# A change to a kernel

A Trainium2 kernel in Tile. Each change is traced through the code before it is run; then its result is given, and at the end why.

## The inputs

From the reference program:

~~~python
kernel_name = 'mk_adj_preln_d4_adj_512_fc15c1'
~~~

The reference program's inputs, by name, type and shape:

~~~text
x: float32 [64, 256, 512]
adj: float32 [64, 256, 256]
L0_gnn_W: float32 [512, 512]
L0_gnn_a: float32 [1024, 1]
L1_gnn_kernel: float32 [512, 512]
L1_gnn_bias: float32 [512]
L2_gnn_kernel: float32 [512, 512]
L3_gnn_W: float32 [512, 1024]
~~~

## The kernel

This version passes the check below.

~~~python
import math
from contextlib import ExitStack
import concourse.bass as bass
import concourse.tile as tile
from concourse import mybir
from concourse._compat import with_exitstack
from concourse.masks import make_identity
F32 = mybir.dt.float32
AF = mybir.ActivationFunctionType
ALU = mybir.AluOpType
AX = mybir.AxisListType
P = 128
EPS_LN = 1e-5
EPS_DEG = 1e-6
ALPHA = 0.2
NEG_INF = -9000000000000000.0
HOP = 0.25
APART = 12.0
STRETCH = 1.1
SPARE = 0.3
A11, A12, A22, S1, S2, S4, S3 = range(7)
B11, B21, B22, T1, T2, T3, T4N = range(7)
class Op:
    def __init__(self, eng, us, fn, tiles, due, urgent):
        self.eng, self.us, self.fn, self.tiles = eng, us, fn, tiles
        self.due, self.urgent = due, urgent
        self.deps, self.heirs = set(), set()
class Plan:
    def __init__(self):
        self.ops, self.writer, self.readers = [], {}, {}
    def add(self, eng, us, fn, reads, writes, tiles, due, urgent):
        if eng not in ("PE", "DMA"):
            us *= STRETCH
        op = Op(eng, us, fn, tiles, due, urgent)
        for k in reads:
            op.deps |= self.writer.get(k, set())
        for k in writes:
            op.deps |= self.writer.get(k, set()) | self.readers.get(k, set())
        for k in reads:
            self.readers.setdefault(k, set()).add(op)
        for k in writes:
            self.writer[k] = {op}
            self.readers[k] = set()
        self.ops.append(op)
        return op
    def place(self, buffers):
        for i, op in enumerate(self.ops):
            op.at, op.waits, op.ready = i, len(op.deps), 0.0
            for d in op.deps:
                d.heirs.add(op)
            for t in op.tiles:
                t.uses += 1
        for op in reversed(self.ops):
            for h in op.heirs:
                op.due = min(op.due, h.due - (HOP if h.eng != op.eng else 0.0))
            op.due -= op.us
        free = {op.eng: 0.0 for op in self.ops}
        waiting = {e: [op for op in self.ops if op.eng == e and not op.waits] for e in free}
        slots = {tag: [0.0] * n for tag, n in buffers.items()}
        def buffers_for(op):
            at, got = 0.0, {}
            for t in op.tiles:
                for t in [t] + t.partners:
                    if t.slot is None and t not in got:
                        held = [k for u, k in got.items() if u.tag == t.tag]
                        best = min(
                            (s, k) for k, s in enumerate(slots[t.tag] + [math.inf])
                            if k not in held
                        )
                        if best[0] == math.inf:
                            return None
                        at, got[t] = max(at, best[0] + HOP), best[1]
            return (at if got else 0.0), got
        for _ in self.ops:
            choice = None
            for eng, ops in waiting.items():
                here = None
                for op in ops:
                    got = buffers_for(op)
                    if got is None:
                        continue
                    ready = max(op.ready, got[0])
                    spare = SPARE if eng == "PE" else 0.0
                    rank = (max(free[eng], ready + spare), not op.urgent, op.due, op.at)
                    if here is None or rank < here[0]:
                        here = (rank, max(free[eng], ready), op, got[1])
                if here and (choice is None or (here[1], here[0]) < (choice[1], choice[0])):
                    choice = here
            assert choice, "no instruction can start"
            _, start, op, got = choice
            waiting[op.eng].remove(op)
            op.start, end = start, start + op.us
            free[op.eng] = start + op.us / 3 if op.eng == "DMA" else end
            for t, k in got.items():
                t.slot = k
                slots[t.tag][k] = math.inf
            for t in op.tiles:
                t.uses -= 1
                t.last = max(t.last, end)
                if not t.uses:
                    slots[t.tag][t.slot] = t.last
            for h in op.heirs:
                h.waits -= 1
                h.ready = max(h.ready, end + (HOP if h.eng != op.eng else 0.0))
                if not h.waits:
                    waiting[h.eng].append(h)
    def emit(self):
        for op in sorted(self.ops, key=lambda op: (op.start, op.at)):
            op.fn()
class Buffered:
    def __init__(self, shape, tag, name):
        self.shape, self.tag, self.name = shape, tag, name
        self.uses, self.slot, self.last, self.tile, self.partners = 0, None, 0.0, None, []
@with_exitstack
def kernel_body(
    ctx: ExitStack,
    tc: tile.TileContext,
    x: bass.AP,
    adj: bass.AP,
    w0: bass.AP,
    a0: bass.AP,
    w1: bass.AP,
    b1: bass.AP,
    w2: bass.AP,
    w3: bass.AP,
    out: bass.AP,
):
    nc = tc.nc
    B, N, F = x.shape
    O = w0.shape[1]
    NC = N // P
    FC = F // P
    FH = FC // 2
    OH = O // 2
    PSUM = bass.MemoryType.PSUM
    assert NC == 2
    const = ctx.enter_context(tc.tile_pool(name="const", bufs=1))
    sb = ctx.enter_context(tc.tile_pool(name="sb", bufs=1))
    ps = ctx.enter_context(tc.tile_pool(name="ps", bufs=1, space=PSUM))
    plan = Plan()
    class Tiles:
        def __init__(self, name, due):
            self.name, self.due, self.tiles = name, due, {}
        def declare(self, name, shape, pool=None, tag=None):
            tag = pool or tag or name
            self.tiles[name] = Buffered(shape, tag, f"{name}_{self.name}")
        def together(self, first, second):
            self.tiles[first].partners.append(self.tiles[second])
        def __getitem__(self, name):
            t = self.tiles[name]
            if t.tile is None:
                t.tile = (ps if t.tag == "ps" else sb).tile(
                    t.shape, F32, tag=f"{t.tag}{t.slot}", bufs=1, name=t.name
                )
            return t.tile
        def op(self, eng, us, fn, reads=(), writes=(), urgent=False):
            if eng == "DMA":
                us = 2.0 + us / 150.0
            named = [k.split(".")[0] for k in list(reads) + list(writes)]
            tiles = [self.tiles[n] for n in dict.fromkeys(named) if n in self.tiles]
            mine = lambda ks: [k if k[0] == "=" else (self.name, k) for k in ks]
            plan.add(eng, us, lambda: fn(self), mine(reads), mine(writes), tiles, self.due, urgent)
    ident = const.tile([P, P], F32, name="ident")
    eye = const.tile([P, NC, N], F32, name="eye")
    minus_half = const.tile([P, NC], F32, name="minus_half")
    bias = const.tile([P, O], F32, name="bias")
    wa = const.tile([P, 2, F], F32, name="wa")
    wb = [const.tile([P, 7, FH, OH], F32, name=f"wb{n}") for n in range(5)]
    def spread(to, col):
        nc.tensor.transpose(to, col.to_broadcast([P, P]), ident)
    def constants():
        op = Tiles("c", 0.0).op
        op("POOL", 0.6, lambda g: make_identity(nc, ident), (), ["=ident"])
        op("POOL", 0.1, lambda g: nc.gpsimd.memset(minus_half, -0.5), (), ["=half"])
        def put_eye(g):
            nc.gpsimd.memset(eye, 0.0)
            for c in range(NC):
                nc.gpsimd.tensor_copy(eye[:, c, c * P : (c + 1) * P], ident)
        op("POOL", 1.1, put_eye, ["=ident"], ["=eye"])
        op("DMA", 256, lambda g: nc.sync.dma_start(
            bias, b1.rearrange("(u o) -> u o", u=1).to_broadcast([P, O])), (), ["=bias"])
    def logit_weights():
        me = Tiles("l", 0.0)
        op, declare = me.op, me.declare
        declare("wa_col", [P, 2, FC])
        for k in range(FC):
            declare(f"w0{k}", [P, O], tag="junk")
            op("DMA", 256, lambda g, k=k: nc.sync.dma_start(
                g[f"w0{k}"], w0[k * P : (k + 1) * P, :]), (), [f"w0{k}"])
        for j in range(2):
            declare(f"a{j}", [P, O], tag="off")
            op("DMA", 256, lambda g, j=j: nc.sync.dma_start(
                g[f"a{j}"],
                a0[j * O : (j + 1) * O, :].rearrange("o u -> u o").to_broadcast([P, O])),
               (), [f"a{j}"])
        for k in range(FC):
            for j in range(2):
                declare(f"junk{j}{k}", [P, O], tag="junk")
                op("DVE", 0.77, lambda g, j=j, k=k: nc.vector.scalar_tensor_tensor(
                    g[f"junk{j}{k}"], g[f"w0{k}"], 1.0, g[f"a{j}"], ALU.mult, ALU.mult,
                    accum_out=g["wa_col"][:, j, k : k + 1]),
                   [f"w0{k}", f"a{j}"], [f"junk{j}{k}", f"wa_col.{j}"])
        for j in range(2):
            declare(f"pw{j}", [P, F], "ps")
            def go(g, j=j):
                for k in range(FC):
                    spread(g[f"pw{j}"][:, k * P : (k + 1) * P], g["wa_col"][:, j, k : k + 1])
            op("PE", 0.6, go, [f"wa_col.{j}", "=ident"], [f"pw{j}"])
            op("ACT", 0.59, lambda g, j=j: nc.scalar.copy(wa[:, j, :], g[f"pw{j}"]),
               [f"pw{j}"], [f"=wa{j}"])
    def weight_sums(op, n, b12):
        w = wb[n]
        key = lambda i: b12 if i is None else f"=wb{n}.{i}"
        part = lambda g, i: g[b12] if i is None else w[:, i]
        for to, i, j in ((T1, None, B11), (T2, B22, T1), (T3, B22, None), (T4N, B21, T2)):
            op("POOL", 1.28, lambda g, to=to, i=i, j=j: nc.gpsimd.tensor_tensor(
                w[:, to], part(g, i), part(g, j), ALU.subtract),
               [key(i), key(j)], [key(to)])
    def weight(n, w):
        me = Tiles(f"w{n}", 0.0)
        me.declare("b12", [P, FH, OH], tag="b12")
        for at, i, j in ((B11, 0, 0), (None, 0, 1), (B22, 1, 1), (B21, 1, 0)):
            block = w[i * FH * P : (i + 1) * FH * P, j * OH : (j + 1) * OH].rearrange(
                "(k p) o -> p k o", p=P
            )
            me.op("DMA", 256, lambda g, at=at, block=block: nc.sync.dma_start(
                g["b12"] if at is None else wb[n][:, at], block),
                  (), ["b12" if at is None else f"=wb{n}.{at}"])
        weight_sums(me.op, n, "b12")
    def last_weight():
        me = Tiles("w3", 0.0)
        op, declare = me.op, me.declare
        for n in range(2):
            declare(f"b12_{n}", [P, FH, OH], tag="b12")
        for c in range(O // P):
            j, o = divmod(c * P, OH)
            declare(f"w3n{c}", [P, 2 * F], tag="h")
            op("DMA", 512, lambda g, c=c: nc.sync.dma_start(
                g[f"w3n{c}"], w3[c * P : (c + 1) * P, :]), (), [f"w3n{c}"])
            for n in range(2):
                for i in range(NC):
                    pw = f"pw{c}{n}{i}"
                    declare(pw, [P, FH, P], "ps")
                    def go(g, c=c, n=n, i=i, pw=pw):
                        for k in range(FH):
                            f0 = n * F + (i * FH + k) * P
                            nc.tensor.transpose(
                                g[pw][:, k], g[f"w3n{c}"][:, f0 : f0 + P], ident
                            )
                    op("PE", 0.23, go, [f"w3n{c}", "=ident"], [pw])
                    at = (B21 if i else B11) if j == 0 else (B22 if i else None)
                    key = f"b12_{n}" if at is None else f"=wb{3 + n}.{at}"
                    op("ACT", 0.38, lambda g, n=n, at=at, o=o, pw=pw: nc.scalar.copy(
                        (g[f"b12_{n}"] if at is None else wb[3 + n][:, at])[:, :, o : o + P],
                        g[pw]), [pw], [key])
        for n in range(2):
            weight_sums(op, 3 + n, f"b12_{n}")
    def quarter(t, i, j):
        return t[:, i, j * OH : (j + 1) * OH]
    def graph(b):
        me = Tiles(str(b), APART * b)
        op, declare, together = me.op, me.declare, me.together
        XS = ["xs.00", "xs.01", "xs.10", "xs.11"]
        declare("xs", [P, NC, F])
        declare("a_nat", [P, NC, N])
        op("DMA", 512, lambda g: nc.sync.dma_start(
            g["xs"], x[b].rearrange("(c p) f -> p c f", p=P)), (), XS)
        op("DMA", 256, lambda g: nc.sync.dma_start(
            g["a_nat"], adj[b].rearrange("(c p) m -> p c m", p=P)), (), ["a_nat"])
        def norm(l, scale=None):
            st, mv, rs, nb, h = (f"{n}{l}" for n in ("stats", "mv", "rstd", "nb", "h"))
            declare(st, [P, NC, 6], tag="stats")
            declare(mv, [P, NC, 2], tag="mv")
            declare(rs, [P, NC], tag="rstd")
            declare(nb, [P, NC], tag="nb")
            declare(h, [P, NC, F], tag="h")
            for c in range(NC):
                op("DVE", 0.69, lambda g, c=c: nc.vector.bn_stats(g[st][:, c, :], g["xs"][:, c, :]),
                   XS[2 * c : 2 * c + 2], [f"{st}.{c}"])
                op("DVE", 0.18, lambda g, c=c: nc.vector.bn_aggr(g[mv][:, c, :], g[st][:, c, :]),
                   [f"{st}.{c}"], [f"{mv}.{c}"])
            op("POOL", 0.31, lambda g: nc.gpsimd.tensor_scalar_add(g[rs], g[mv][:, :, 1], EPS_LN),
               [f"{mv}.0", f"{mv}.1"], [rs])
            op("POOL", 0.72, lambda g: nc.gpsimd.tensor_tensor(g[rs], g[rs], minus_half, ALU.pow),
               [rs, "=half"], [rs])
            if scale is not None:
                op("DVE", 0.2, lambda g: nc.vector.tensor_tensor(g[rs], g[rs], g[scale], ALU.mult),
                   [rs, scale], [rs])
            op("DVE", 0.3, lambda g: nc.vector.scalar_tensor_tensor(
                g[nb], g[mv][:, :, 0], -1.0, g[rs], ALU.mult, ALU.mult),
               [f"{mv}.0", f"{mv}.1", rs], [nb])
            for c in range(NC):
                op("ACT", 0.81, lambda g, c=c: nc.scalar.activation(
                    g[h][:, c, :], g["xs"][:, c, :], AF.Relu, bias=g[nb][:, c : c + 1],
                    scale=g[rs][:, c : c + 1]), XS[2 * c : 2 * c + 2] + [nb, rs], [f"{h}.{c}"])
        def left_sums(lo, hi, xw, tag):
            declare(xw, [P, 7, FH, P], tag=tag)
            put = lambda *n: [f"{xw}.{i}" for i in n]
            op("ACT", 0.59, lambda g: nc.scalar.copy(
                g[xw][:, A12 : A22 + 1].rearrange("p h k n -> p k h n"),
                g[hi].rearrange("p k (h n) -> p k h n", h=NC)), [hi], put(A12, A22), urgent=True)
            op("ACT", 0.38, lambda g: nc.scalar.copy(g[xw][:, A11], g[lo][:, :, :P]),
               [lo], put(A11), urgent=True)
            op("DVE", 0.43, lambda g: nc.vector.tensor_tensor(
                g[xw][:, S1], g[lo][:, :, P:], g[xw][:, A22], ALU.add),
               [lo] + put(A22), put(S1), urgent=True)
            op("DVE", 0.43, lambda g: nc.vector.tensor_tensor(
                g[xw][:, S2], g[xw][:, S1], g[xw][:, A11], ALU.subtract),
               put(S1, A11), put(S2), urgent=True)
            for i, o in ((A22, S3), (A12, S4)):
                op("POOL", 0.85, lambda g, i=i, o=o: nc.gpsimd.tensor_tensor(
                    g[xw][:, o], g[xw][:, i], g[xw][:, S2], ALU.subtract),
                   put(i, S2), put(o), urgent=True)
        def aggregate(h, moving, l):
            for half in range(2):
                pt = f"pt{l}_{half}"
                declare(pt, [P, FH, N], "ps")
                def go(g, half=half, pt=pt):
                    for kk in range(FH):
                        k = half * FH + kk
                        for c in range(NC):
                            nc.tensor.matmul(
                                g[pt][:, kk, :],
                                lhsT=g[h][:, c, k * P : (k + 1) * P],
                                rhs=g[moving][:, c, :],
                                start=(c == 0),
                                stop=(c == NC - 1),
                            )
                op("PE", 1.73, go, [f"{h}.0", f"{h}.1", moving], [pt])
            together(f"pt{l}_0", f"pt{l}_1")
            left_sums(f"pt{l}_0", f"pt{l}_1", f"xw{l}", "xw")
        PLACE = {(0, 0): 0, (0, 1): 1, (1, 1): 2}
        def project(operands, l, keep, keep_us, total, last):
            kept = f"c{l}"
            declare(kept, [P, 3, OH], tag="c")
            for t in "zyv":
                declare(f"p{t}{l}", [P, OH], "ps")
            def product(bank, left, right, start):
                t = f"p{bank}{l}"
                ends = len(operands) * FH - 1
                def go(g):
                    for i, (xw, n_w) in enumerate(operands):
                        for k in range(FH):
                            at = i * FH + k
                            nc.tensor.matmul(
                                g[t],
                                lhsT=g[xw][:, left, k],
                                rhs=wb[n_w][:, right, k],
                                start=start and at == 0,
                                stop=at == ends,
                                skip_group_check=True,
                            )
                op("PE", 0.864 * len(operands), go,
                   [f"{xw}.{left}" for xw, _ in operands] + [f"=wb{n_w}.{right}" for _, n_w in operands]
                   + ([] if start else [t]), [t])
            def snap(bank, i, j):
                eng, fn = keep(i, j)
                at = PLACE[i, j]
                op(eng, keep_us, lambda g: fn(g, g[kept][:, at], g[f"p{bank}{l}"]),
                   [f"p{bank}{l}", "=bias"], [f"{kept}.{i}{j}"], urgent=True)
            def add(bank, i, j):
                at = PLACE[i, j]
                op("DVE", total[0], lambda g: total[1](g, i, g[kept][:, at], g[f"p{bank}{l}"]),
                   [f"p{bank}{l}", f"{kept}.{i}{j}"], [f"{kept}.{i}{j}"], urgent=True)
            product("z", A11, B11, True)
            snap("z", 0, 0)
            product("v", S1, T1, True)
            product("z", S2, T2, False)
            snap("z", 0, 1)
            product("y", A12, B21, True)
            add("y", 0, 0)
            product("z", S3, T3, False)
            snap("z", 1, 1)
            add("v", 1, 1)
            product("z", A22, T4N, False)
            last(f"pz{l}")
            product("v", S4, B22, False)
            add("v", 0, 1)
        def plain_keep(i, j):
            return "ACT", lambda g, to, block: nc.scalar.copy(to, block)
        plain_total = (0.43, lambda g, i, to, block: nc.vector.tensor_tensor(to, block, to, ALU.add))
        def both(t):
            return t[:, 0:2].rearrange("p a o -> p (a o)")
        def pieces(l):
            kept = f"c{l}"
            return (
                (1, "xs.10", lambda g: g[f"pz{l}"], [f"pz{l}"], lambda g: quarter(g["xs"], 1, 0), ["xs.10"], 256),
                (1, "xs.11", lambda g: g[kept][:, 2], [f"{kept}.11"], lambda g: quarter(g["xs"], 1, 1), ["xs.11"], 256),
                (0, "xs.0", lambda g: both(g[kept]), [f"{kept}.00", f"{kept}.01"], lambda g: g["xs"][:, 0, :], ["xs.00", "xs.01"], 512),
            )
        declare("pa", [P, NC, N], "ps")
        def transpose_a(g):
            for m in range(NC):
                for c in range(NC):
                    nc.tensor.transpose(
                        g["pa"][:, m, c * P : (c + 1) * P],
                        g["a_nat"][:, c, m * P : (m + 1) * P], ident
                    )
        op("PE", 0.45, transpose_a, ["a_nat", "=ident"], ["pa"])
        declare("aT", [P, NC, N])
        op("ACT", 0.59, lambda g: nc.scalar.copy(g["aT"], g["pa"]), ["pa"], ["aT"], urgent=True)
        declare("deg", [P, NC])
        declare("dh", [P, NC])
        declare("rdeg", [P, NC])
        norm(0)
        op("DVE", 0.67, lambda g: nc.vector.tensor_reduce(g["deg"], g["a_nat"], AX.X, ALU.add),
           ["a_nat"], ["deg"])
        op("POOL", 0.36, lambda g: nc.gpsimd.tensor_scalar_add(g["dh"], g["deg"], 1.0), ["deg"], ["dh"])
        op("POOL", 0.72, lambda g: nc.gpsimd.tensor_tensor(g["dh"], g["dh"], minus_half, ALU.pow),
           ["dh", "=half"], ["dh"])
        op("DVE", 0.18, lambda g: nc.vector.tensor_scalar_max(g["rdeg"], g["deg"], EPS_DEG),
           ["deg"], ["rdeg"])
        op("DVE", 0.18, lambda g: nc.vector.reciprocal(g["rdeg"], g["rdeg"]), ["rdeg"], ["rdeg"])
        declare("lg", [P, 2, NC])
        for j in range(2):
            for c in range(NC):
                declare(f"junk{j}{c}", [P, F], tag="junk")
                op("DVE", 0.77, lambda g, j=j, c=c: nc.vector.scalar_tensor_tensor(
                    g[f"junk{j}{c}"], g["h0"][:, c, :], 1.0, wa[:, j, :], ALU.mult, ALU.mult,
                    accum_out=g["lg"][:, j, c : c + 1]),
                   [f"h0.{c}", f"=wa{j}"], [f"junk{j}{c}", f"lg.{j}{c}"])
        declare("pl", [P, N], "ps")
        def spread_logits(g):
            for c in range(NC):
                spread(g["pl"][:, c * P : (c + 1) * P], g["lg"][:, 0, c : c + 1])
        op("PE", 0.23, spread_logits, ["lg.00", "lg.01", "=ident"], ["pl"])
        declare("e", [P, NC, N], tag="mva")
        for c in range(NC):
            op("ACT", 0.47, lambda g, c=c: nc.scalar.activation(
                g["e"][:, c, :], g["pl"], AF.Identity, bias=g["lg"][:, 1, c : c + 1]),
               ["pl", f"lg.1{c}"], [f"e.{c}"], urgent=True)
        E = ["e.0", "e.1"]
        declare("off", [P, NC, N])
        op("DVE", 0.48, lambda g: nc.vector.tensor_scalar(
            g["off"], g["aT"], 0.5, NEG_INF, ALU.is_le, ALU.mult), ["aT"], ["off"])
        op("DVE", 0.69, lambda g: nc.vector.scalar_tensor_tensor(
            g["e"], g["e"], ALPHA, g["e"], ALU.mult, ALU.max), E, E)
        op("DVE", 0.69, lambda g: nc.vector.scalar_tensor_tensor(
            g["e"], g["aT"], 0.5, g["e"], ALU.is_gt, ALU.mult), E + ["aT"], E)
        op("DVE", 0.69, lambda g: nc.vector.tensor_tensor(g["e"], g["e"], g["off"], ALU.add),
           E + ["off"], E)
        declare("top", [P, NC])
        op("DVE", 0.68, lambda g: nc.vector.tensor_reduce(g["top"], g["e"], AX.X, ALU.max, negate=True),
           E, ["top"])
        declare("den", [P, NC])
        for c in range(NC):
            op("ACT", 0.69, lambda g, c=c: nc.scalar.activation(
                g["e"][:, c, :], g["e"][:, c, :], AF.Exp, bias=g["top"][:, c : c + 1],
                accum_out=g["den"][:, c : c + 1]), [f"e.{c}", "top"], [f"e.{c}", f"den.{c}"])
        op("DVE", 0.17, lambda g: nc.vector.reciprocal(g["den"], g["den"]),
           ["den.0", "den.1"], ["den.0", "den.1"])
        for c in range(NC):
            op("DVE", 0.37, lambda g, c=c: nc.vector.tensor_scalar_mul(
                g["e"][:, c, :], g["e"][:, c, :], g["den"][:, c : c + 1]),
               [f"e.{c}", f"den.{c}"], [f"e.{c}", "e"])
        aggregate("h0", "e", 0)
        def elu0(i, key, y, y_keys, to, to_keys, n, tag):
            us = 0.42 if n == 256 else 0.61
            ex = f"ex{tag}"
            declare(ex, [P, n], tag=f"ex{n}")
            op("ACT", us, lambda g: nc.scalar.activation(g[ex], y(g), AF.Relu, scale=-1.0),
               y_keys, [ex], urgent="pz0" in y_keys)
            op("ACT", us, lambda g: nc.scalar.activation(g[ex], g[ex], AF.Exp, scale=-1.0), [ex], [ex])
            us = 0.43 if n == 256 else 0.69
            op("DVE", us, lambda g: nc.vector.scalar_tensor_tensor(
                to(g), y(g), 0.0, to(g), ALU.max, ALU.add), y_keys + to_keys, to_keys,
               urgent="pz0" in y_keys)
            op("DVE", us, lambda g: nc.vector.scalar_tensor_tensor(
                to(g), g[ex], -1.0, to(g), ALU.add, ALU.add), [ex] + to_keys, to_keys)
        first, second, third = pieces(0)
        project([("xw0", 0)], 0, plain_keep, 0.38, plain_total, lambda _: elu0(*first, "a"))
        elu0(*second, "b")
        elu0(*third, "c")
        norm(1, "dh")
        declare("ahT", [P, NC, N], tag="mva")
        op("POOL", 1.28, lambda g: nc.gpsimd.tensor_tensor(g["ahT"], g["aT"], eye, ALU.add),
           ["aT", "=eye"], ["ahT"])
        aggregate("h1", "ahT", 1)
        def scaled(g, i, to, block, j):
            nc.vector.scalar_tensor_tensor(
                to, block, g["dh"][:, i : i + 1], bias[:, j * OH : (j + 1) * OH], ALU.mult, ALU.add
            )
        def scaled_keep(i, j):
            return "DVE", lambda g, to, block: scaled(g, i, to, block, j)
        scaled_total = (0.49, lambda g, i, to, block: nc.vector.scalar_tensor_tensor(
            to, block, g["dh"][:, i : i + 1], to, ALU.mult, ALU.add))
        def relu_add(i, key, y, y_keys, to, to_keys, n):
            op("DVE", 0.43 if n == 256 else 0.69, lambda g: nc.vector.scalar_tensor_tensor(
                to(g), y(g), 0.0, to(g), ALU.max, ALU.add), y_keys + to_keys, to_keys,
               urgent="pz3" in y_keys)
        first, second, third = pieces(1)
        def last1(pz):
            declare("v1", [P, OH], tag="ex256")
            op("DVE", 0.49, lambda g: scaled(g, 1, g["v1"], g[pz], 0), [pz, "=bias"], ["v1"], urgent=True)
            relu_add(1, "xs.10", lambda g: g["v1"], ["v1"], first[4], first[5], 256)
        project([("xw1", 1)], 1, scaled_keep, 0.49, scaled_total, last1)
        relu_add(*second)
        relu_add(*third)
        norm(2)
        declare("mask", [P, NC])
        for c in range(NC):
            declare(f"junkm{c}", [P, F], tag="junk")
            op("ACT", 0.91, lambda g, c=c: nc.scalar.activation(
                g[f"junkm{c}"], g["xs"][:, c, :], AF.Abs, bias=g["xs"][:, c, 0:1], scale=-1.0,
                accum_out=g["mask"][:, c : c + 1]),
               XS[2 * c : 2 * c + 2], [f"junkm{c}", f"mask.{c}"])
        op("DVE", 0.17, lambda g: nc.vector.tensor_scalar(g["mask"], g["mask"], 0.0, None, ALU.is_gt),
           ["mask.0", "mask.1"], ["mask.0", "mask.1"])
        aggregate("h2", "aT", 2)
        def masked(i, key, y, y_keys, to, to_keys, n, tag):
            v = f"v2{tag}"
            declare(v, [P, n], tag=f"ex{n}")
            op("ACT", 0.5 if n == 256 else 0.72, lambda g: nc.scalar.activation(
                g[v], y(g), AF.Relu, scale=g["mask"][:, i : i + 1]), y_keys + [f"mask.{i}"], [v],
               urgent="pz2" in y_keys)
            op("DVE", 0.43 if n == 256 else 0.69, lambda g: nc.vector.tensor_tensor(
                to(g), g[v], to(g), ALU.add), [v] + to_keys, to_keys)
        first, second, third = pieces(2)
        project([("xw2", 2)], 2, plain_keep, 0.38, plain_total, lambda _: masked(*first, "a"))
        masked(*second, "b")
        masked(*third, "c")
        norm(3)
        declare("pr", [P, N], "ps")
        def spread_rdeg(g):
            for c in range(NC):
                spread(g["pr"][:, c * P : (c + 1) * P], g["rdeg"][:, c : c + 1])
        op("PE", 0.23, spread_rdeg, ["rdeg", "mv3.0", "=ident"], ["pr"])
        for c in range(NC):
            op("DVE", 0.43, lambda g, c=c: nc.vector.tensor_tensor(
                g["aT"][:, c, :], g["aT"][:, c, :], g["pr"], ALU.mult), ["pr", "aT"],
               ["aT", f"aT3.{c}"], urgent=True)
        for half in range(2):
            ph = f"ph_{half}"
            declare(ph, [P, FH, N], "ps")
            def transpose_h(g, half=half, ph=ph):
                for kk in range(FH):
                    k = half * FH + kk
                    for c in range(NC):
                        nc.tensor.transpose(
                            g[ph][:, kk, c * P : (c + 1) * P],
                            g["h3"][:, c, k * P : (k + 1) * P], ident
                        )
            op("PE", 0.45, transpose_h, ["h3.0", "h3.1", "=ident"], [ph])
        together("ph_0", "ph_1")
        left_sums("ph_0", "ph_1", "hw", "hw")
        aggregate("h3", "aT", 3)
        project([("hw", 3), ("xw3", 4)], 3, plain_keep, 0.38, plain_total,
                lambda _: relu_add(*pieces(3)[0]))
        _, second, third = pieces(3)
        relu_add(*second)
        relu_add(*third)
        op("DMA", 512, lambda g: nc.sync.dma_start(
            out[b].rearrange("(c p) f -> p c f", p=P), g["xs"]), XS, [])
    constants()
    logit_weights()
    weight(0, w0)
    weight(1, w1)
    weight(2, w2)
    last_weight()
    for b in range(B):
        graph(b)
    buffers = dict(
        xs=5, a_nat=2, aT=5, h=5, mva=4, xw=4, hw=1, c=3, off=2, junk=4, b12=1, ex256=3, ex512=2,
        wa_col=1, ps=8,
    )
    for tag in ("stats", "mv", "rstd", "nb", "deg", "dh", "rdeg", "lg", "top", "den", "mask"):
        buffers[tag] = 6
    plan.place(buffers)
    with tc.manual_schedule():
        plan.emit()
_INS = [
    "x", "adj", "L0_gnn_W", "L0_gnn_a", "L1_gnn_kernel", "L1_gnn_bias",
    "L2_gnn_kernel", "L3_gnn_W",
]
_OUTS = [((64, 256, 512), "float32")]
def kernel(**inputs):
    import numpy as _np
    import concourse.bacc as _bacc
    import concourse.tile as _tile
    from concourse import mybir as _mybir
    from concourse.bass_utils import run_bass_kernel_spmd as _run
    nc = _bacc.Bacc("TRN2", target_bir_lowering=False, num_devices=1)
    arrays, args = {}, []
    for name in _INS:
        a = _np.ascontiguousarray(inputs[name])
        arrays[f"in_{name}_dram"] = a
        args.append(nc.dram_tensor(f"in_{name}_dram", a.shape, _mybir.dt.from_np(a.dtype), kind="ExternalInput").ap())
    for i, (shape, dtype) in enumerate(_OUTS):
        dt = _mybir.dt.from_np(_np.dtype(dtype))
        args.append(nc.dram_tensor(f"out_{i}_dram", shape, dt, kind="ExternalOutput").ap())
    with _tile.TileContext(nc) as tc:
        kernel_body(tc, *args)
    r = _run(nc, [arrays], core_ids=[0])
    got = tuple(r.results[0][f"out_{i}_dram"] for i in range(len(_OUTS)))
    return got[0]
~~~

## The check

Each version is built for the chip and then run in the instruction-level simulator with its race detector on. The run must end, and the outputs must be finite and agree with the reference within bounds. A version can fail by a data race, a semaphore race, a deadlock, NaN or inf, wrong values, a read of memory that it has not written, or a refusal by the build. The simulator fills memory that was never written with NaN and refuses most reads of bytes that still belong to an earlier tile. Tile gives a tile its slot at its first write; tiles of one tag take their slots in the order in which the code first writes them, while other ready work may be reordered; a deadlock over slots is found when the kernel is built. The race detector takes semaphore waits and drains, with what follows from them, as order. Queue order serves between TensorE's matmuls and transposes, except in the row-tile case below; on another engine it does not order a compute instruction's write after an earlier compute instruction's read, whatever the distance. It also counts as data races, when nothing orders them, two engines on one PSUM bank and 32-partition quadrant, reads included; two matmuls from different row tiles of one tiling mode into one bank and quadrant; and two Pool instructions in which different Q7 cores both read or both write the same 16 partitions, the cores being counted from each operand's start partition. A wait on an engine's compute instruction covers its earlier compute instructions. Most reads of SBUF or PSUM bytes last written under another tensor's name are refused, padding included.

## Change 1, to the kernel above

~~~diff
--- before.py
+++ after.py
@@ -10,13 +10,14 @@
 ALU = mybir.AluOpType
 AX = mybir.AxisListType
 P = 128
+BANK = 512
 EPS_LN = 1e-5
 EPS_DEG = 1e-6
 ALPHA = 0.2
 NEG_INF = -9000000000000000.0
 HOP = 0.25
-APART = 12.0
-STRETCH = 1.1
+APART = 14.0
+STRETCH = 1.15
 SPARE = 0.3
 A11, A12, A22, S1, S2, S4, S3 = range(7)
 B11, B21, B22, T1, T2, T3, T4N = range(7)
@@ -148,10 +149,13 @@
             self.tiles[first].partners.append(self.tiles[second])
         def __getitem__(self, name):
             t = self.tiles[name]
-            if t.tile is None:
-                t.tile = (ps if t.tag == "ps" else sb).tile(
-                    t.shape, F32, tag=f"{t.tag}{t.slot}", bufs=1, name=t.name
-                )
+            if t.tile is None and t.tag == "ps":
+                bank = ps.tile([P, BANK], F32, tag=f"ps{t.slot}", bufs=1, name=t.name)
+                t.tile = bank[:, : math.prod(t.shape[1:])]
+                if len(t.shape) == 3:
+                    t.tile = t.tile.rearrange("p (a b) -> p a b", a=t.shape[1])
+            elif t.tile is None:
+                t.tile = sb.tile(t.shape, F32, tag=f"{t.tag}{t.slot}", bufs=1, name=t.name)
             return t.tile
         def op(self, eng, us, fn, reads=(), writes=(), urgent=False):
             if eng == "DMA":
~~~

### Trace

1. The hunks, in order.
- `BANK = 512`: a new constant, in fp32 columns.
- `APART` 12.0 to 14.0, `STRETCH` 1.1 to 1.15: these alter `due` and `us` in the planner, hence emit order and the slot of every tag (`xs`, `h`, `junk`, `ps` and the rest).
- `__getitem__`: a PSUM tile is now allocated as `[P, BANK]` under tag `ps{t.slot}`, sliced to `math.prod(t.shape[1:])` columns and rearranged to three dims where declared so. The SBUF branch keeps the old call.

2. PSUM space. One tile is 512 × 4 B = 2048 B per partition. `buffers` has `ps=8`, so the tags are `ps0` to `ps7`, each with `bufs=1`: 8 × 2048 = 16384 B. The Trainium skill ("PSUM — Partial Sum Buffer") gives 8 banks of 2 KiB per partition, which is 16384 B. The total fits exactly, and every tag has one size on every schedule. No SBUF shape or count changes.

3. The views. The output is (64, 256, 512) and `NC == 2`, so N = 256, F = 512, FC = 4, FH = 2. The residual add into `xs` makes O = 512, OH = 256.
- `pw{j}` `[P, 512]`: 512 columns, flat.
- `pw{c}{n}{i}` `[P, 2, 128]`: 256 columns, a = 2, b = 128.
- `pt`, `ph`, `pa` `[P, 2, 256]`: 512 columns, a = 2, b = 256.
- `pz`, `py`, `pv`, `pl`, `pr` `[P, 256]`: 256 columns, flat.

Does any slice exceed the bank, or any split fail to divide? The largest product is 512, and 256/2 and 512/2 are whole. Each view starts at column 0 with the strides of the old tile: `g[pt][:, 1, :]` is columns 256 to 511, `g[pw][:, 1]` columns 128 to 255. No PSUM tile is declared with four dims.

4. `t.tile` is now an access pattern, not a tile object. Are the later uses still legal?
- `g[hi].rearrange("p k (h n) -> p k h n", h=NC)` splits 256 into 2 × 128 within k, giving `[P, 2, 2, 128]`, against an SBUF destination of the same shape.
- `g[lo][:, :, P:]` selects columns 128 to 255 and 384 to 511.
- `nc.tensor.matmul(g[t], ...)` writes 256 fp32 columns, within one bank.

All later dims step inside the partition row. The readers of these views are ACT and DVE ops only; the POOL ops in `left_sums` name `g[xw]` alone, and the store DMA names `g["xs"]`. Each DVE op has one PSUM tensor input, for example `tensor_tensor(to, block, to, ALU.add)` with `to` in `g[kept]`.

5. Are unwritten columns read? For a 256-column view, columns 256 to 511 still hold an earlier tile's bytes. Every read goes through `g[name]`, which returns the slice, so they are out of reach. Inside the slice:
- `pl`, `pr`: `spread` writes c = 0 (0 to 127) and c = 1 (128 to 255).
- `pa`: (m, c) = (0,0), (0,1), (1,0), (1,1) cover 4 × 128 = 512.
- `pw{j}`: k = 0 to 3 cover 512.
- `pz`: `product("z", A11, B11, True)` writes all 256 before `snap`.

Each writer precedes its reader through the plan key of the tile.

6. Accumulation bits. `start=True` clears the written-bits over the whole bank. In `aggregate`, kk = 0 runs c = 0 (start) and c = 1 (stop) on columns 0 to 255; kk = 1 then starts on columns 256 to 511, after the first group has ended, clearing bits but no data. In `project`, `pz`, `pv`, `py` are open together. Can `product("v", S1, T1, True)` clear the bits of `pz` before `product("z", S2, T2, False)`? `place` sets `slots[t.tag][k] = math.inf` until the last use, so `pv` gets another slot, another tag, and by step 2 another full bank.

7. New schedule: reuse of a slot. Suppose tile A frees slot 3 at `t.last` and B takes it. `buffers_for` gives `at = best[0] + HOP`, so B's first op starts at least 0.25 after the end of A's last op. `emit` sorts by `start`, so all uses of A are traced before B's `ps.tile(...)` call. The waits come from Tile's release of A, not from the estimated times. Partners (`pt_0`/`pt_1`, `ph_0`/`ph_1`) both receive slots at the op of `pt_0` or `ph_0` when that op is placed first, under the same `at`.

8. New schedule: reads that the plan does not declare, since emit order defines the dataflow.
- `scaled` and `scaled_total` read `dh` undeclared. They follow `xw1`, `h1`, `rstd1`, and `norm(1, "dh")` reads `[rs, scale]` after the `pow`, so the write is ordered before them.
- Release of `dh`: the plan frees its slot after that `norm` op, while `project` of layer 1 still reads it. Can another graph take the slot first? There are 6 slots and `min` picks the one freed earliest. Graphs 0 to 5 take slots 0 to 5 (all at 0.0), and graph 6 reuses the oldest. A `dh` write needs `deg`, which needs `a_nat` (2 slots), and an `a_nat` slot is freed only after `transpose_a` and the reduce. Its `pa` bank is held until `aT` is copied, and `aT` has 5 slots held to layer 3. So early graphs can run ahead by a few, but a sixth later graph writing `dh` during layer 1 of graph b requires about seven graphs in flight against `aT=5`. With graph b holding one `aT` slot, b+1 to b+4 hold the rest; b+5 and b+6 can load `a_nat` and write `dh`. Graph b+6 would reuse a slot only if it is free and oldest, and `due` = 14 × 6 = 84 µs later ranks it last. A larger `APART` widens that gap. This is bounded by priority, not closed by a line.
- `aggregate("h0", "e", 0)` reads key `"e"`, whose writer is only the c = 1 multiply. Can the c = 0 multiply be emitted after it? Both wait on the same reciprocal, on DVE, with equal `us`. The c = 1 op is not an heir of c = 0 on any other key, but `writes` of both include `"e"`, so `op.deps |= self.writer.get(k)` chains c = 1 after c = 0. The same chain holds for `"aT"` in layer 3.

9. Can `assert choice` fire under the new times? An op stalls when its tag has no free slot. `hw=1`, `b12=1` and `ps=8` are tightest; a project holds three banks, an aggregate two. `xs=5` caps the graphs in flight. The greedy placement over 64 graphs cannot be run by hand; larger `APART` favours older graphs more strongly, which lowers the overlap. If the placement completes, emit order is a serial order consistent with step 7, so no slot cycle arises in the build.

10. Weighing. No certain fault was found. The possible ones, in order of being met: a planner stall at build (step 9), then early reuse of a `dh` slot (step 8), both dependent on the schedule. The riskiest new access is the read of 256-column views inside reused banks, closed by `t.tile = bank[:, : math.prod(t.shape[1:])]`. The version is expected to pass.

Verdict before the run: it passes the check (chance of passing: 84 in 100).

### Result

The version deadlocked.

~~~text
DeadlockException: Deadlock detected!
Tile dh_10_1696 (needed by I-1697, InstTensorScalarPtr from kernel.py::412) is waiting for a slot of tag 'dh4' of pool 'sb' (bufs=1); all of that tag's slots are held by dh_4_760.
If the tiles on a line above must be live at the same time, raise bufs= for their tag or give some of them another tag.
  line 595, in kernel: with _tile.TileContext(nc) as tc:
~~~

## Trying a fix

Step 8 found this: `dh_10` wants `dh4` while `dh_4` holds it, exactly graph b+6 reusing a slot the plan freed after `norm(1, "dh")`, although `scaled` and `scaled_total` read it later. The new `APART` and `STRETCH` only exposed this; the three layer 1 reads must be declared.

~~~diff
--- before.py
+++ after.py
@@ -338,4 +338,5 @@
             kept = f"c{l}"
             declare(kept, [P, 3, OH], tag="c")
+            degree = ["dh"] if l == 1 else []
             for t in "zyv":
                 declare(f"p{t}{l}", [P, OH], "ps")
@@ -362,9 +363,9 @@
                 at = PLACE[i, j]
                 op(eng, keep_us, lambda g: fn(g, g[kept][:, at], g[f"p{bank}{l}"]),
-                   [f"p{bank}{l}", "=bias"], [f"{kept}.{i}{j}"], urgent=True)
+                   [f"p{bank}{l}", "=bias"] + degree, [f"{kept}.{i}{j}"], urgent=True)
             def add(bank, i, j):
                 at = PLACE[i, j]
                 op("DVE", total[0], lambda g: total[1](g, i, g[kept][:, at], g[f"p{bank}{l}"]),
-                   [f"p{bank}{l}", f"{kept}.{i}{j}"], [f"{kept}.{i}{j}"], urgent=True)
+                   [f"p{bank}{l}", f"{kept}.{i}{j}"] + degree, [f"{kept}.{i}{j}"], urgent=True)
             product("z", A11, B11, True)
             snap("z", 0, 0)
@@ -496,5 +497,5 @@
         def last1(pz):
             declare("v1", [P, OH], tag="ex256")
-            op("DVE", 0.49, lambda g: scaled(g, 1, g["v1"], g[pz], 0), [pz, "=bias"], ["v1"], urgent=True)
+            op("DVE", 0.49, lambda g: scaled(g, 1, g["v1"], g[pz], 0), [pz, "=bias", "dh"], ["v1"], urgent=True)
             relu_add(1, "xs.10", lambda g: g["v1"], ["v1"], first[4], first[5], 256)
         project([("xw1", 1)], 1, scaled_keep, 0.49, scaled_total, last1)
~~~

Each layer 1 op that reads `dh` now counts as a use, so its slot stays at `math.inf` until the last one, and graph 10 can be emitted on `dh4` only afterwards. No space is added. Longer holding of the six `dh` slots shifts the schedule and could stall the planner, but older graphs already own theirs and can finish. No other undeclared tile read was found, so a pass is likely. Chance of passing: 90 in 100.

The patched version passed the check.

The pass confirms that declaring the late `dh` reads removes this deadlock and that the planner still completes. It does not test the four edits apart, nor which constant exposed the fault, and the patched version was not run on a chip. The patch cures the fault and keeps all of change 1. It gives up the early reuse of a `dh` slot during layer 1.

## Why change 1 failed

Tile releases a tile only after all its accessors, while `place` counts `t.uses` from the named keys alone. An access that the read list leaves out can therefore be emitted after the next owner of the slot. Under `tc.manual_schedule()` that closes a cycle if the access depends on work ordered behind the waiting write. The original kernel had the same undeclared reads; its planned times protected them, not a declared order.

On a chip. The build stops while the instructions are being ordered, so no program exists and nothing reaches a chip.

The trace in hindsight. Step 8 found the early release of `dh` and then discounted it: "`due` = 14 × 6 = 84 µs later ranks it last. A larger `APART` widens that gap." It assumed that `due` delays an op. In `place`, `rank` begins with `max(free[eng], ready + spare)`; `due` is the third key and only breaks ties. A ready `dh` write runs on an idle Pool however late its `due`.

The step's own count left `dh` of b+6 reachable. It is looser still: `a_nat` is released once `transpose_a` and the reduce end, so a `pa` bank is needed and no `aT` slot.

The step also never followed the reuse to a failure kind. Step 9's "so no slot cycle arises in the build" rests on step 7's "all uses of A are traced before B's", which holds only for declared uses. Step 9's "`xs=5` caps the graphs in flight" is false for this path: the `a_nat` load, the `deg` reduce and the `dh` write name no `xs` key, and the two graphs in the message span seven. Step 10 ranked a planner stall first; the placement completed.

To carry over. Where a kernel's own planner frees slots by declared keys, compare each op's key list with the tiles its function touches; an undeclared late read makes any change of the planned times or of the buffer counts a possible slot deadlock at build. Check whether a priority such as `due` holds an op back or only breaks ties.
